# A change to a kernel

A Trainium2 kernel in Tile. Each change is traced through the code before it is run; then its result is given, and at the end why.

## The inputs

From the reference program:

~~~python
kernel_name = 'mk_seq_postln_d4_jaxref_r8_66d21c'
~~~

The reference program's inputs, by name, type and shape:

~~~text
L0_attn_tokens: float32 [8, 256, 128]
L0_attn_norm_w: float32 [128]
L0_attn_a: float32 [16, 64, 64]
L0_attn_b: float32 [16, 8, 64]
L0_attn_c: float32 [16, 64, 8]
L0_attn_skip: float32 [16, 8]
L0_attn_w_out: float32 [128, 128]
L0_attn_b_out: float32 [128]
L0_ffn_router_w: float32 [8, 128]
L0_ffn_w1: float32 [8, 128, 256]
L0_ffn_w2: float32 [8, 256, 128]
L1_attn_latent_queries: float32 [1, 64, 16, 8]
L1_attn_W_k: float32 [128, 128]
L1_attn_W_v: float32 [128, 128]
L1_attn_W_g: float32 [1024, 128]
L1_attn_W_p: float32 [128, 128]
L1_ffn_gate_w: float32 [64, 128]
L1_ffn_gate_bias: float32 [64]
L1_ffn_eg_w: float32 [64, 64, 128]
L1_ffn_eu_w: float32 [64, 64, 128]
L1_ffn_ed_w: float32 [64, 128, 64]
L1_ffn_sg_w: float32 [128, 128]
L1_ffn_su_w: float32 [128, 128]
L1_ffn_sd_w: float32 [128, 128]
L2_attn_Wq: float32 [128, 128]
L2_attn_Wk: float32 [128, 128]
L2_attn_Wv: float32 [128, 256]
L2_attn_Wg: float32 [128, 256]
L2_attn_Wgk: float32 [128, 4]
L2_attn_bgk: float32 [4]
L2_attn_Wo: float32 [256, 128]
L2_attn_gnorm_w: float32 [64]
L2_ffn_router_w: float32 [160, 128]
L2_ffn_expert_bias: float32 [160]
L2_ffn_w_gate: float32 [160, 64, 128]
L2_ffn_w_down: float32 [160, 128, 64]
L2_ffn_w_gate_shared: float32 [64, 128]
L2_ffn_w_down_shared: float32 [128, 64]
L3_attn_ln1_w: float32 [6, 128]
L3_attn_ln1_b: float32 [6, 128]
L3_attn_wq: float32 [6, 128, 128]
L3_attn_wk: float32 [6, 128, 128]
L3_attn_wv: float32 [6, 128, 128]
L3_attn_wo: float32 [6, 128, 128]
L3_attn_bo: float32 [6, 128]
L3_attn_ln2_w: float32 [6, 128]
L3_attn_ln2_b: float32 [6, 128]
L3_attn_w1: float32 [6, 128, 512]
L3_attn_w2: float32 [6, 512, 128]
L3_ffn_router_prob: float32 [4, 256, 4]
L3_ffn_norm_w: float32 [128]
L3_ffn_norm_b: float32 [128]
L3_ffn_q_w: float32 [128, 128]
L3_ffn_q_b: float32 [128]
L3_ffn_k_w: float32 [128, 128]
L3_ffn_k_b: float32 [128]
L3_ffn_v_w: float32 [128, 128]
L3_ffn_v_b: float32 [128]
L3_ffn_o_w: float32 [128, 128]
L3_ffn_o_b: float32 [128]
~~~

## The kernel

This version passes the check below. Parts that the changes do not touch are left out, as marked.

~~~python
from contextlib import ExitStack
import numpy as np
import concourse.bass as bass
import concourse.tile as tile
from concourse import mybir
from concourse.masks import make_identity
from concourse._compat import with_exitstack
F32 = mybir.dt.float32
I32 = mybir.dt.int32
U32 = mybir.dt.uint32
AF = mybir.ActivationFunctionType
ALU = mybir.AluOpType
AX = mybir.AxisListType
P = 128
B, T, D = 8, 256, 128
NT = B * T
NG = 4
GT = NT // NG
HT = NT // 2
TILE, BLOCK = 64, 8
EXPERTS, TOP = 160, 8
NEG = -1.0e30
class Lane:
    def __init__(self, tc, ctx, i):
        self.i = i
        self.small = ctx.enter_context(tc.tile_pool(name=f"small{i}", bufs=3))
        self.ps = ctx.enter_context(tc.tile_pool(name=f"ps_{i}", bufs=2, space=bass.MemoryType.PSUM))
        self.work = None
@with_exitstack
def tile_post_ln_blocks(ctx: ExitStack, tc: tile.TileContext, I, out: bass.AP):
    nc = tc.nc
    V, S, G, PE = nc.vector, nc.scalar, nc.gpsimd, nc.tensor
    const = ctx.enter_context(tc.tile_pool(name="const", bufs=1))
    lanes = [Lane(tc, ctx, i) for i in range(2)]
    norms = [ctx.enter_context(tc.tile_pool(name=f"norm{g}", bufs=2)) for g in range(NG)]
    xs = [ctx.enter_context(tc.tile_pool(name=f"xs{g}", bufs=2)) for g in range(NG)]
    dram = ctx.enter_context(tc.tile_pool(name="dram", bufs=1, space=bass.MemoryType.DRAM))
    def bank(pool):
        return pool.tile([P, 512], F32, tag=pool.name, name=pool.name)
    def quarters(t):
        return t.rearrange("p (a b) -> p a b", b=P)
    def load(pool, key, tag=None):
        ap = I[key]
        t = pool.tile(list(ap.shape), F32, tag=tag or key, name=tag or key)
        nc.sync.dma_start(out=t, in_=ap)
        return t
    def load_row(pool, key):
        n = I[key].shape[1]
        t = pool.tile([P, n], F32, tag=key, name=key)
        nc.sync.dma_start(out=t, in_=I[key].partition_broadcast(P))
        return t
    ident = const.tile([P, P], F32, tag="ident", name="ident")
    make_identity(nc, ident)
    magic = const.tile([P, 16], U32, tag="magic", name="magic")
    V.memset(magic, 0x5F3759E0)
    ones = const.tile([P, 160], F32, tag="ones", name="ones")
    V.memset(ones, 1.0)
    def bc_last(ap, n):
        return ap.unsqueeze(len(ap.shape)).to_broadcast(list(ap.shape) + [n])
    def inv_sqrt(pool, var, n, eps, scale=1.0):
        def t(tag, dt=F32):
            return pool.tile([P, n], dt, tag=f"{tag}{n}", name=tag)
# ... lines 63 to 76 left out
    def normalize(g, dst, src, eps=1e-5):
        st = norms[g].tile([P, 4, 6], F32, tag="bn_st", name="bn_st")
        mv = norms[g].tile([P, 4, 2], F32, tag="bn_mv", name="bn_mv")
# ... lines 80 to 83 left out
        off = norms[g].tile([P, 2], F32, tag="bn_off", name="bn_off")
# ... lines 85 to 93 left out
    def transpose4(src, pool):
        ps = quarters(bank(pool))
        for j in range(4):
            PE.transpose(ps[:, j, :], src[:, j, :], ident)
        return ps
    x, xT = [None] * NG, [None] * NG
    acc = [None] * NG
    def tokens(g, src):
        t = xs[g].tile([P, 4, D], F32, tag="x", name="x")
        normalize(g, t, src)
        return t
    def transposed(ln, g, src):
        t = xtp[g].tile([P, GT], F32, tag="xT", name="xT")
        S.copy(quarters(t), transpose4(src, ln.ps))
        return t
    def mixed(ln, g, src):
        x[g] = tokens(g, src)
        xT[g] = transposed(ln, g, x[g])
    def close(ln, g):
        y = xs[g].tile([P, GT], F32, tag="x", name="y")
        V.tensor_tensor(y, acc[g], xT[g], ALU.add)
        x[g] = tokens(g, transpose4(quarters(y), ln.ps))
        xT[g] = transposed(ln, g, x[g])
    def l0_attn(x):
        TB = 16
        cols = [slice(32 * c, 32 * c + 32) for c in range(4)]
        sides = [slice(0, 64), slice(64, 128)]
        with ExitStack() as es:
            wp = es.enter_context(tc.tile_pool(name="l0w", bufs=1))
            wk = es.enter_context(tc.tile_pool(name="l0k", bufs=2))
# ... lines 124 to 132 left out
            xnT = wp.tile([P, T // 2, 2, B], F32, tag="xnT", name="xnT")
            xd = wp.tile([P, T // 2, 2, 2, B], F32, tag="xd", name="xd")
            outsT = wp.tile([P, B, T], F32, tag="outsT", name="outsT")
            states = []
            for h in range(2):
                states.append([])
                for k in range(2):
                    t = wp.tile([P, TB * 4 * 32 + 8], F32, tag=f"st{h}{k}", name=f"st{h}{k}")
                    (V if h else G).memset(t, 0.0)
                    states[h].append(t)
            for g in range(NG):
                sq = wk.tile([P, 4, D], F32, tag="sq", name="sq")
                G.tensor_tensor(out=sq, in0=x[g], in1=x[g], op=ALU.mult)
                ms = lanes[g % 2].small.tile([P, 4], F32, tag="ms", name="ms")
                V.tensor_reduce(ms, sq, AX.X, ALU.add)
                r = inv_sqrt(norms[g], ms, 4, 1e-4, 1.0 / D)
                xs = wk.tile([P, 4, D], F32, tag="xs", name="xs")
# ... lines 150 to 162 left out
            ps_m = es.enter_context(tc.tile_pool(name="ps_s", bufs=4, space=bass.MemoryType.PSUM))
            HB = TB // 2
            def inputs(n):
# ... lines 166 to 169 left out
                def product(u, h, s, c):
                    return PE.matmul(
                        us[h][sides[c], :, u, s, :, c, :],
                        lhsT=b_sb[:, u, 4 * h + 2 * s + c, :],
                        rhs=xd[:, n // 2 : (n + HB) // 2, u, :, :],
                        start=(u == 0 and s == 0),
                        stop=False,
                        skip_group_check=True,
                    )
# ... lines 179 to 182 left out
                return us, todo
            def outputs(blk):
                st = [states[h][blk % 2][:, : TB * 4 * 32] for h in range(2)]
                st = [t.rearrange("p (t u k e z b) -> p t u k e z b", t=TB // 2, u=2, k=4, e=2, z=2) for t in st]
                pm = bank(lanes[blk % 2].ps)[:, : TB * 2 * B].rearrange(
                    "p (u t e b) -> p u t e b", u=2, t=TB // 2, e=2
                )
                ts = slice(blk * TB // 2, (blk + 1) * TB // 2)
                def product(u, k, q):
                    return PE.matmul(
                        pm[cols[q], u],
                        lhsT=c_sb[:, u, 2 * q + k, :],
                        rhs=st[q // 2][:, :, u, 2 * (q % 2) + k, :, 1, :],
                        start=(u == 0 and k == 0),
                        stop=(u == 1 and k == 1),
                        skip_group_check=True,
                    )
                def finish():
                    for u in range(2):
                        o = outsT[:, :, blk * TB : (blk + 1) * TB].rearrange("p b (t u) -> p t u b", u=2)[:, :, u]
                        V.scalar_tensor_tensor(o, xnT[:, ts, u], skip, pm[:, u, :, 0], ALU.mult, ALU.add)
                        V.tensor_tensor(o, pm[:, u, :, 1], o, ALU.add)
# ... lines 205 to 208 left out
            for f in todo:
                f()
            last = None
            def in_turn(m):
                nonlocal last
                if last is not None:
                    behind(m.ins, last, "steps in turn")
                last = m.ins
            outs, finish, ended = [], None, [[], []]
            prev = [states[h][1][:, (TB - 1) * 128 :] for h in range(2)]
            for n in range(T):
                t, blk = n % TB, n // TB
                if t == 0 and blk:
                    outs, finish = outputs(blk - 1)
                if n % HB == 0:
                    now, ins = us, []
                    if n + HB < T:
                        us, ins = inputs(n + HB)
                for h in range(2):
                    for s in range(2):
                        for c in range(2):
                            k = 2 * s + c
                            in_turn(PE.matmul(
                                now[h][sides[c], n % HB // 2, n % 2, s].rearrange("p e f b -> p (e f b)"),
                                lhsT=a_sb[:, n % 2, 4 * h + k, :],
                                rhs=prev[h][:, 32 * k + 8 * (1 - c) : 32 * k + 8 * (1 - c) + 32],
                                start=False,
                                stop=(n % HB == HB - 1),
                                skip_group_check=True,
                            ))
                    st = states[h][blk % 2]
                    made_by = S.activation(
                        st[:, t * 128 : t * 128 + 128].rearrange("p (k e z b) -> p k e z b", k=4, e=2, z=2)[:, :, :, 1],
                        now[h][:, n % HB // 2, n % 2].rearrange("p s e f b -> p (s e) f b"),
                        AF.Tanh,
                    ).ins
                    if t == 0 and blk > 1:
                        tc.add_manual_dep(
                            made_by, ended[h][blk - 2].name,
                            mybir.DependencyInfo(mybir.DependencyClass.Sync, mybir.DependencyReason.DATA),
                            reason="the buffer's last block is done",
                        )
                    if t == TB - 1:
                        ended[h].append(made_by)
                    prev[h] = st[:, t * 128 : t * 128 + 136]
                    if h == 0:
                        more, ins = ins[:2], ins[2:]
                    else:
                        more, outs = (outs[:4], outs[4:]) if n % 4 == 3 else ([], outs)
                    for f in more:
                        in_turn(f())
                    if finish and not outs:
                        finish()
                        finish = None
            outs, finish = outputs(T // TB - 1)
            for f in outs:
                f()
            finish()
            for g in range(NG):
                xb = wk.tile([P, 4, D], F32, tag="sq", name="xb")
                V.scalar_tensor_tensor(
                    xb, x[g], 2.0, bout.unsqueeze(1).to_broadcast([P, 4, D]), ALU.mult, ALU.add
                )
                ps = quarters(bank(lanes[g % 2].ps))
                for j in range(4):
                    i = 4 * g + j
                    PE.matmul(
                        ps[:, j, :],
                        lhsT=outsT[:, i // 2, (i % 2) * P : (i % 2) * P + P],
                        rhs=woT,
                        start=True,
                        stop=True,
                    )
                V.tensor_tensor(xb, ps, xb, ALU.add)
                mixed(lanes[g % 2], g, xb)
    def experts(half, name, units, func, comb_d, rows, gated=False, shared=None, also=None):
        chunk = 2
        for g in half:
            acc[g] = bank(ps_o)
        todo = []
        def down(w, h, g, begin, end):
            PE.matmul(acc[g], lhsT=w, rhs=h, start=begin, stop=end, skip_group_check=True)
        def run(u, wg, wu, wd, bc, begin, end):
            for i, g in enumerate(half):
                pg = bank(ps_m)
                PE.matmul(pg, lhsT=wg, rhs=xT[g], start=True, stop=True)
                h = mp.tile([P, GT], F32, tag="h", name="h", bufs=4)
                gate = S.activation(h, pg, func).ins
                if wu is not None:
                    pu = bank(ps_m)
                    PE.matmul(pu, lhsT=wu, rhs=xT[g], start=True, stop=True)
                    V.tensor_tensor(h, h, pu, ALU.mult)
                if bc is not None:
                    V.tensor_tensor(h, h, bc[:, i * GT : (i + 1) * GT], ALU.mult)
                if also is not None:
                    also(half[0] // 2, u, i, gate)
                todo.append((wd, h, g, begin, end))
                if len(todo) > 2:
                    down(*todo.pop(0))
        bc, have = None, None
        for u in range(units):
            c = u % chunk
            if c == 0:
                w = []
                for part in ("g", "u", "d") if gated else ("g", "d"):
                    t = mp.tile([P, chunk, P], F32, tag="w" + part, name="w" + part)
                    nc.sync.dma_start(out=t, in_=I[f"{name}_w{part}"][:, u : u + chunk, :])
                    w.append(t)
            if rows(u) != have:
                have = rows(u)
                bc = mp.tile([P, HT], F32, tag="bc", name="bc")
                n = P // len(have)
                for i, e in enumerate(have):
                    nc.sync.dma_start(
                        out=bc[i * n : (i + 1) * n, :], in_=comb_d[e : e + 1, :].partition_broadcast(n)
                    )
            run(
                u, w[0][:, c, :], w[1][:, c, :] if gated else None, w[-1][:, c, :], bc,
                u == 0, u == units - 1 and shared is None,
            )
        if shared is not None:
            run(units, *shared, None, False, True)
        while todo:
            down(*todo.pop(0))
    def l0_experts(half):
        experts(half, "F0", 16, AF.Gelu, comb0[half[0] // 2], lambda u: [u // 2], also=clear)
    def l1_experts(half):
        experts(half, "F1", 32, AF.Silu, comb1[half[0] // 2], lambda u: [2 * u, 2 * u + 1], True, shared1)
    def clear(h, u, i, after):
        n = places // (4 * P)
        at = u * 2 + i
        for b in range(at * n // 32, (at + 1) * n // 32):
            ld = nc.sync.dma_start(
                out=placed[h][b * 4 * P : (b + 1) * 4 * P, :].rearrange("(p c) d -> p c d", c=4),
                in_=zero.unsqueeze(1).to_broadcast([P, 4, D]),
            ).ins
            tc.add_manual_dep(
                ld, after.name, mybir.DependencyInfo(mybir.DependencyClass.Sync, mybir.DependencyReason.DATA),
                reason="behind the scan",
            )
    def to_dram(ln, g, comb_d, cg, n):
        ps = bank(ln.ps)
        for j in range(4):
            PE.transpose(ps[:n, j * P : (j + 1) * P], cg[:, j, :], ident)
        ct = ln.route.tile([P, GT], F32, tag="ct", name="ct")[:n]
        S.copy(ct, ps[:n])
        nc.sync.dma_start(out=comb_d[g // 2][:, (g % 2) * GT : (g % 2 + 1) * GT], in_=ct)
    own_blocks = EXPERTS // BLOCK
    blocks = own_blocks + HT * TOP // TILE // BLOCK
    places = blocks * BLOCK * TILE
    chosen, upto, count, weight = [None] * NG, [None] * NG, [None] * NG, [None] * NG
    row, share, placed_at = [None] * NG, [None] * NG, [None] * NG
    sums = [None] * NG
    placing = [[], []]
    rest = [None]
    tile_of = [None, None]
    def behind(ins, other, why):
        tc.add_manual_dep(
            ins, other.name, mybir.DependencyInfo(mybir.DependencyClass.NoSync, mybir.DependencyReason.DATA), reason=why
        )
    def pause(after):
        for _ in range(3):
            after, last = G.memset(idle, 0.0).ins, after
            behind(after, last, "a rest between transfers")
        rest[0] = after
    def ranks(ln, g, sel, cg, rk, part):
        n = EXPERTS
        chosen[g], weight[g] = sel, cg
        V.tensor_tensor(part[:, 0, :], sel[:, 0, :], sel[:, 1, :], ALU.add)
        for j in range(2):
            V.tensor_tensor(part[:, j + 1, :], part[:, j, :], sel[:, j + 2, :], ALU.add)
        for h in range(2):
            ps = bank(ln.ps)[:, : 2 * n].rearrange("p (a b) -> p a b", b=n)
            PE.matmul(ps, lhsT=upper, rhs=sel[:, 2 * h : 2 * h + 2, :], start=True, stop=False, skip_group_check=True)
            if h == 0:
                PE.matmul(ps[:, 1, :], lhsT=ones[:, :P], rhs=sel[:, 0, :], start=False, stop=True, skip_group_check=True)
            else:
                PE.matmul(ps, lhsT=ones[:, :P], rhs=part[:, :2, :], start=False, stop=True, skip_group_check=True)
            S.copy(rk[:, 2 * h : 2 * h + 2, :], ps)
        pc = bank(ln.ps)[:, :n]
        PE.matmul(pc, lhsT=ones[:, :P], rhs=part[:, 2, :], start=True, stop=True)
        cnt = pp.tile([P, EXPERTS], F32, tag=f"cnt{g % 2}", name="cnt")
        V.tensor_copy(cnt, pc)
        upto[g], count[g] = rk, cnt
    def plan(half):
        n = EXPERTS
        def t(tag, dt=F32):
            return pp.tile([P, n], dt, tag=tag, name=tag)
        c0, c1 = (count[g] for g in half)
        whole, size, end, jump = t("whole", U32), t("size"), t("end"), t("jump")
        V.tensor_tensor(size, c0, c1, ALU.add)
        V.tensor_scalar(size, size, TILE - 1.0, TILE - 1.0, ALU.add, ALU.max)
        V.tensor_copy(whole, size)
        V.tensor_scalar(whole, whole, 0xFFFFFFFF - (TILE - 1), None, ALU.bitwise_and)
        V.tensor_scalar(size, whole, -float(TILE), 0.0, ALU.add, ALU.max)
        V.tensor_tensor_scan(end, ones, size, 0.0, ALU.mult, ALU.add)
        et = pp.tile([P, 1], F32, tag="et", name="et")
        own = t("own_c")
        V.scalar_tensor_tensor(own, end, tile_at, ones, ALU.is_le, ALU.mult, accum_out=et)
        V.tensor_scalar(et, et, n - 1.0, None, ALU.min)
        pe = bank(lanes[0].ps)[:1, :P]
        PE.transpose(pe, et, ident)
        ei = pp.tile([1, P], I32, tag="ei", name="ei", bufs=2)
        V.tensor_copy(ei, pe)
        V.tensor_tensor(end, end, size, ALU.subtract)
        V.scalar_tensor_tensor(jump, end, TILE * (n - 1.0), first_at, ALU.add, ALU.subtract)
        placing[half[0] // 2] = []
        tile_of[half[0] // 2] = ei
        for g, c in zip(half, (None, c0)):
            place(lanes[g % 2], g, c, jump)
    def place(ln, g, before, jump):
        n, k, h = EXPERTS, TOP, g // 2
        at = upto[g]
        if before is not None:
            V.tensor_tensor(at, at, before.unsqueeze(1).to_broadcast([P, 4, n]), ALU.add)
        far = parts(ln, "gw", n)[0]
        V.scalar_tensor_tensor(
            far, at, float(TILE), jump.unsqueeze(1).to_broadcast([P, 4, n]), ALU.is_gt, ALU.mult
        )
        V.tensor_tensor(at, at, first_at.unsqueeze(1).to_broadcast([P, 4, n]), ALU.add)
        V.tensor_tensor(at, at, far, ALU.add)
        V.tensor_tensor(at, at, chosen[g], ALU.mult)
        p8 = ln.pick.tile([P, 4, 8], F32, tag="p8", name="p8")
        for j in range(4):
            V.max(out=p8[:, j, :], in_=at[:, j, :])
        p, q, rw = (ln.pick.tile([P, 4, k], U32, tag=f"pl{i}", name=f"pl{i}") for i in range(3))
        V.tensor_scalar(p, p8[:, :, :k], -1.0, None, ALU.add)
        V.tensor_scalar(rw, p, P - 1, 2, ALU.bitwise_and, ALU.logical_shift_left)
        V.tensor_scalar(q, p, 7, 3, ALU.logical_shift_right, ALU.bitwise_and)
        V.tensor_tensor(rw, rw, q, ALU.bitwise_or)
        V.tensor_scalar(p, p, 0xFFFFFFFF - (TILE * BLOCK - 1), None, ALU.bitwise_and)
        V.tensor_tensor(rw, rw, p, ALU.bitwise_or)
        row[g] = rw
        for j in range(4):
            for c in range(k):
                i = G.indirect_dma_start(
                    placed[h][:, :], bass.IndirectOffsetOnAxis(rw[:, j, c : c + 1], 0), x[g][:, j, :], None
                ).ins
                group = f"place{h}"
                if placing[h]:
                    tc.declare_no_dep(i, group=group, reason="no two tokens have the same row")
                tc.add_to_no_dep_group(group, i)
                placing[h].append(i)
                if rest[0] is not None:
                    behind(i, rest[0], "a rest between transfers")
                pause(i)
        placed_at[g] = at, p8
    def shares(ln, g):
        n, k = EXPERTS, TOP
        at, p8 = placed_at[g]
        w8 = ln.pick.tile([P, 4, 8], F32, tag="w8", name="w8")
        junk = ln.pick.tile([P, n], F32, tag="junk", name="junk", bufs=1)
        for j in range(4):
            for c in range(k):
                V.scalar_tensor_tensor(
                    junk, at[:, j, :], p8[:, j, c : c + 1], weight[g][:, j, :], ALU.is_equal, ALU.mult,
                    accum_out=w8[:, j, c : c + 1],
                )
        share[g] = w8
    def shared(ln, g):
        wg, wd = shared2
        m = wd.shape[0]
        h_ = silu2(ln.pick, m, bank(ln.ps), wg, xT[g])
        py = quarters(bank(ln.ps))
        for j in range(4):
            PE.matmul(py[:, j, :], lhsT=h_[:, j * P : (j + 1) * P], rhs=wd, start=True, stop=True)
        y = xs[g].tile([P, 4, D], F32, tag="x", name="yb")
        V.scalar_tensor_tensor(y, py, 0.5, x[g], ALU.mult, ALU.add)
        sums[g] = y
    def silu2(pool, m, ps, w, src):
        ps = ps[:m]
        PE.matmul(ps, lhsT=w, rhs=src, start=True, stop=True)
        t = pool.tile([P, GT], F32, tag="sh", name="sh", bufs=1)[:m]
        S.activation(t, ps, AF.Tanh, scale=0.5)
        V.scalar_tensor_tensor(t, t, 1.0, ps, ALU.add, ALU.mult)
        return t
    def routed_experts(half):
        hf = half[0] // 2
        n = TILE
        for blk in range(blocks):
            rows = slice(blk * BLOCK * TILE, (blk + 1) * BLOCK * TILE)
            xb = sp.tile([P, 4, D], F32, tag="xb", name="xb")
            ld = nc.sync.dma_start(out=xb, in_=placed[hf][rows, :].rearrange("(p c) d -> p c d", c=4)).ins
            for i in placing[hf]:
                tc.add_manual_dep(
                    ld, i.name, mybir.DependencyInfo(mybir.DependencyClass.Sync, mybir.DependencyReason.DATA),
                    reason="rows of the block",
                )
            w = sp.tile([P, BLOCK * 3 * n], F32, tag="w", name="w")
            if blk < own_blocks:
                es = slice(blk * BLOCK, (blk + 1) * BLOCK)
                wg = w[:, : BLOCK * n].rearrange("p (i c) -> p i c", c=n)
                wd = w[:, BLOCK * n : 2 * BLOCK * n].rearrange("p (i c) -> p i c", c=D)
                nc.sync.dma_start(out=wg, in_=I["F2_wg"][:, es, :])
                nc.sync.dma_start(out=wd, in_=I["F2_wd"][:, es.start // 2 : es.stop // 2, :])
                wd = [wd[i % 2 * n : (i % 2 + 1) * n, i // 2, :] for i in range(BLOCK)]
            else:
                at = (blk - own_blocks) * BLOCK
                es = nc.values_load_multi_w_load_instructions(
                    tile_of[hf][:, at : at + BLOCK], engines=[mybir.EngineType.SP], min_val=0, max_val=EXPERTS - 1,
                    skip_runtime_bounds_check_because="the numbers are held between 0 and the last expert",
                )[1]
                wg = w.rearrange("p (i c) -> p i c", c=3 * n)
                for i, e in enumerate(es):
                    nc.sync.dma_start(
                        out=wg[:, i, :], in_=I["F2_w"][bass.ds(e, 1), :, :].rearrange("e p c -> p (e c)")
                    )
                wd = [wg[i % 2 * n : (i % 2 + 1) * n, i, n:] for i in range(BLOCK)]
            xg = sp.tile([P, GT], F32, tag="xg", name="xg")
            V.tensor_copy(quarters(xg), transpose4(xb, ps_m))
            pg = bank(ps_m)[:, : GT // 2]
            pt = pg.rearrange("p (a b) -> p a b", b=n)
            for i in range(BLOCK):
                PE.matmul(
                    pt[i % 2 * n : (i % 2 + 1) * n, i // 2, :],
                    lhsT=wg[:, i, :n], rhs=xg[:, i * n : (i + 1) * n], start=True, stop=True,
                )
            h = xg[:, : GT // 2]
            S.activation(h, pg, AF.Tanh, scale=0.5)
            V.scalar_tensor_tensor(h, h, 1.0, pg, ALU.add, ALU.mult)
            h = h.rearrange("p (a b) -> p a b", b=n)
            po = quarters(bank(ps_o))
            for i in range(BLOCK):
                k = slice(i % 2 * n, (i % 2 + 1) * n)
                PE.matmul(po[k, i // 2, :], lhsT=h[k, i // 2, :], rhs=wd[i], start=True, stop=True)
            ob = sp.tile([P, 4, D], F32, tag="ob", name="ob")
            S.copy(ob, po)
            S.dma_start(out=made[hf][rows, :].rearrange("(p c) d -> p c d", c=4), in_=ob)
    def gather(ln, g):
        y = sums[g]
        for j in range(4):
            got = gp.tile([P, 8, D], F32, tag="got", name="got")
            for c in range(TOP):
                i = G.indirect_dma_start(
                    got[:, c, :], None, made[g // 2][:, :], bass.IndirectOffsetOnAxis(row[g][:, j, c : c + 1], 0)
                ).ins
                behind(i, rest[0], "a rest between transfers")
                pause(i)
            for c in range(TOP):
                V.scalar_tensor_tensor(
                    y[:, j, :], got[:, c, :], share[g][:, j, c : c + 1], y[:, j, :], ALU.mult, ALU.add
                )
        x[g] = tokens(g, y)
    def top_k(ln, dst, vals, work, n, k):
        m8 = ln.small.tile([P, 8], F32, tag="m8", name="m8")
        w2 = ln.pick.tile([P, 168], F32, tag="m_rep", name="m_rep", bufs=2)[:, : n + 8 - k]
        V.max(out=m8, in_=work)
        if k < 8:
            V.memset(m8[:, k:], NEG)
        V.match_replace(out=w2, in_to_replace=m8, in_values=work, imm_value=2.0 * NEG)
        V.tensor_tensor(dst, vals, w2[:, :n], ALU.not_equal)
        return m8
    def logits_of(ln, g, w, n):
        ps = bank(ln.ps)[:, : 4 * n].rearrange("p (a b) -> p a b", b=n)
        for j in range(4):
            PE.matmul(ps[:, j, :], lhsT=xT[g][:, j * P : (j + 1) * P], rhs=w, start=True, stop=True)
        return ps
    def route_tile(ln, n, tag):
        return ln.route.tile([P, 264], F32, tag=tag, name=tag)[:, : 4 * n].rearrange("p (a b) -> p a b", b=n)
    def parts(ln, tag, *sizes):
        t = ln.work.tile([P, sum(4 * n for n in sizes)], F32, tag=tag, name=tag)
        at, out = 0, []
        for n in sizes:
            out.append(t[:, at : at + 4 * n].rearrange("p (a b) -> p a b", b=n))
            at += 4 * n
        return out
    def divide(ln, sel, n, eps, scale):
        sm = ln.small.tile([P, 4], F32, tag="sm", name="sm")
        V.tensor_reduce(sm, sel, AX.X, ALU.add)
        if eps:
            V.tensor_scalar(sm, sm, eps, None, ALU.add)
        V.reciprocal(sm, sm)
        if scale != 1.0:
            V.tensor_scalar(sm, sm, scale, None, ALU.mult)
        V.tensor_tensor(sel, sel, bc_last(sm, n), ALU.mult)
    def l0_route(ln, g):
        lg, sel, ex = route_tile(ln, 14, "r1"), route_tile(ln, 8, "r2"), route_tile(ln, 8, "r3")
        ps = logits_of(ln, g, router0, 8)
        V.memset(lg[:, :, 8:], NEG)
        V.tensor_copy(lg[:, :, :8], ps)
        for j in range(4):
            m8 = top_k(ln, sel[:, j, :], lg[:, j, :8], lg[:, j, :], 8, 2)
            V.tensor_scalar(ex[:, j, :], lg[:, j, :8], m8[:, 0:1], None, ALU.subtract)
        S.activation(ex, ex, AF.Exp)
        V.tensor_tensor(ex, ex, sel, ALU.mult)
        divide(ln, ex, 8, 0.0, 1.0)
        to_dram(ln, g, comb0, ex, 8)
    def l1_route(ln, g):
        sc, ms, sel = route_tile(ln, 64, "r1"), route_tile(ln, 66, "r2"), route_tile(ln, 64, "r3")
        S.activation(sc, logits_of(ln, g, router1, 64), AF.Sigmoid)
        V.tensor_tensor(sc, sc, bias1.unsqueeze(1).to_broadcast([P, 4, 64]), ALU.add)
        gs = ln.small.tile([P, 4, 12], F32, tag="gs", name="gs")
        V.memset(gs[:, :, 8:], NEG)
        V.tensor_reduce(gs[:, :, :8], sc.rearrange("p a (g e) -> p a g e", e=8), AX.X, ALU.max)
        gm = ln.small.tile([P, 4, 8], F32, tag="gm", name="gm")
        for j in range(4):
            top_k(ln, gm[:, j, :], gs[:, j, :8], gs[:, j, :], 8, 4)
        V.memset(ms[:, :, 64:], NEG)
        for j in range(4):
            V.tensor_tensor(
                ms[:, j, :64].rearrange("p (g e) -> p g e", e=8),
                sc[:, j, :].rearrange("p (g e) -> p g e", e=8),
                bc_last(gm[:, j, :], 8),
                ALU.mult,
            )
            top_k(ln, sel[:, j, :], ms[:, j, :64], ms[:, j, :], 64, 6)
        V.tensor_tensor(sel, sel, ms[:, :, :64], ALU.mult)
        divide(ln, sel, 64, 1e-8, 1.0)
        to_dram(ln, g, comb1, sel, 64)
    def l2_route(ln, g):
        pr, sel, rk = parts(ln, "zb", 160, 160, 160)
        for h in range(2):
            ps = bank(ln.ps)[:, :320].rearrange("p (a b) -> p a b", b=160)
            for j in range(2):
                i = 2 * h + j
                PE.matmul(
                    ps[:, j, :], lhsT=xT[g][:, i * P : (i + 1) * P], rhs=router2, start=True, stop=True
                )
            V.tensor_tensor(
                pr[:, 2 * h : 2 * h + 2, :], ps, bias2.unsqueeze(1).to_broadcast([P, 2, 160]), ALU.add
            )
        S.activation(pr, pr, AF.Sigmoid)
        for j in range(4):
            top_k(ln, sel[:, j, :], pr[:, j, :], pr[:, j, :], 160, 8)
        V.tensor_tensor(pr, sel, pr, ALU.mult)
        divide(ln, pr, 160, 1e-9, 1.25)
        ranks(ln, g, sel, pr, rk, parts(ln, "vs", 160)[0])
        shared(ln, g)
    def l1_attn(es):
        H, L = 16, 64
        sc = 1.0 / np.sqrt(8.0)
        wp = es.enter_context(tc.tile_pool(name="a1w", bufs=1))
        for ln in lanes:
            ln.work = es.enter_context(tc.tile_pool(name=f"a1k{ln.i}", bufs=1))
        wkT, wksT, wvT, wgT, wpT, qblk = (
            load(wp, "A1_" + k) for k in ("wk", "wks", "wv", "wg", "wp", "q")
        )
        cos, sin, cmask, bmask = (load(wp, "A1_" + k) for k in ("cos", "sin", "cmask", "bmask"))
        def run(ln, g):
            wk = ln.work
            kT = wk.tile([P, 4, L], F32, tag="kT", name="kT")
            vs = wk.tile([P, 2, D], F32, tag="vs", name="vs")
            pT = wk.tile([P, 2, 8, P], F32, tag="pT", name="pT")
            xa = wk.tile([P, 4, L], F32, tag="xa", name="xa")
            S.copy(xa, quarters(xT[g])[:, :, :L])
            pk, pr = (bank(ln.ps)[:, : 4 * L].rearrange("p (a b) -> p a b", b=L) for _ in range(2))
            PE.matmul(pk, lhsT=wkT, rhs=xa, start=True, stop=True)
            PE.matmul(pr, lhsT=wksT, rhs=xa, start=True, stop=True)
            t = wk.tile([P, 4, L], F32, tag="rope", name="rope")
# ... lines 658 to 669 left out
            for jj in range(4):
# ... lines 671 to 674 left out
                s = wk.tile([P, 8, L], F32, tag="s", name="s", bufs=2)
# ... lines 676 to 678 left out
                m = ln.small.tile([P, 8], F32, tag="m", name="m")
# ... lines 680 to 682 left out
                z = ln.small.tile([P, 8], F32, tag="z", name="z")
# ... lines 684 to 691 left out
            xb = wk.tile([P, 4, D], F32, tag="s", bufs=2, name="xb")
            wT = wk.tile([P, GT], F32, tag="s", bufs=2, name="wT")
            for b in range(2):
                at = wk.tile([P, 8, D], F32, tag="at", name="at")
# ... lines 696 to 700 left out
                gT = wk.tile([P, 8, T], F32, tag="gT", name="gT")
                for h in range(2):
                    i = 2 * b + h
                    gs = wk.tile([P, H, L], F32, tag="gs", name="gs", bufs=2)
                    m = ln.small.tile([P, H], F32, tag="gm", name="gm")
# ... lines 706 to 715 left out
                    z = ln.small.tile([P, H], F32, tag="gz", name="gz")
# ... lines 717 to 734 left out
    def l2_attn(es):
        H, DK, DV = 4, 32, 64
        wp = es.enter_context(tc.tile_pool(name="a2w", bufs=1))
        for ln in lanes:
            ln.work = es.enter_context(tc.tile_pool(name=f"a2k{ln.i}", bufs=1))
# ... lines 740 to 743 left out
        def run(ln, g):
            wk, small = ln.work, ln.small
            qT = wk.tile([P, GT], F32, tag="qT", name="qT")
            kT = wk.tile([P, GT], F32, tag="kT", name="kT")
            z = small.tile([P, 4, H], F32, tag="z", name="z")
# ... lines 749 to 751 left out
            e = small.tile([P, 4, H], F32, tag="e", name="e")
            S.activation(e, z, AF.Abs)
            S.activation(e, e, AF.Exp, scale=-1.0)
            S.activation(e, e, AF.Ln, bias=1.0)
            V.tensor_scalar(z, z, 0.0, None, ALU.min)
            V.tensor_tensor(z, z, e, ALU.subtract)
            V.tensor_scalar(z, z, 1.0 / 16.0, None, ALU.mult)
            zb = wk.tile([P, 4, H, P], F32, tag="zb", name="zb")
# ... lines 760 to 765 left out
            ncum = small.tile([P, 4, H], F32, tag="ncum", name="ncum")
# ... lines 767 to 771 left out
            vs = wk.tile([P, 4, H * DV], F32, tag="vs", name="vs")
            gw = wk.tile([P, 4, H, DV], F32, tag="gw", name="gw")
# ... lines 774 to 780 left out
            xb = wk.tile([P, 4, D], F32, tag="xb", name="xb")
            oTs = []
            for b in range(2):
                c0, c1 = b * T, b * T + P
                decs = []
                for h in range(H):
# ... lines 787 to 789 left out
                    dec = wk.tile([P, 3 * P], F32, tag="dec", name="dec", bufs=5)
# ... lines 791 to 801 left out
                    V.tensor_tensor(dec, dec, ps[:, : 3 * P], ALU.mult)
                    decs.append(dec)
                po = bank(ln.ps)
                for h, dec in enumerate(decs):
# ... lines 806 to 810 left out
                o = wk.tile([P, 8, DV], F32, tag="o", name="o", bufs=2)
                po = po.rearrange("p (a d) -> p a d", d=DV)
                S.activation(o, po, AF.Square)
                ms = small.tile([P, 8], F32, tag="ms", name="ms")
# ... lines 815 to 818 left out
                oT = wk.tile([P, 4, P], F32, tag="oT", name="oT", bufs=2)
                S.copy(oT, transpose4(o.rearrange("p (k h) d -> p k (h d)", h=2), ln.ps))
                oTs.append(oT)
            py = quarters(bank(ln.ps))
            for b in range(2):
# ... lines 824 to 832 left out
    def l3_attn(es):
        H, DH, DEPTH = 8, 16, 6
        wp = es.enter_context(tc.tile_pool(name="a3w", bufs=1))
# ... lines 836 to 839 left out
        def normed(ln, g, src, k, i):
            zn = ln.work.tile([P, 4, D], F32, tag="zn", name="zn")
            normalize(g, zn, src)
            t = ln.work.tile([P, GT], F32, tag="nT", name="nT")
            S.activation(
                quarters(t), transpose4(zn, ln.ps), AF.Identity,
                bias=lnp[k + "_b"][:, i : i + 1], scale=lnp[k + "_w"][:, i : i + 1],
            )
            return t
        def layer(ln, g, y, i, wqv, wkk, wo, w1, w2):
            wk, small = ln.work, ln.small
            nT = normed(ln, g, y, "ln1", i)
            qs = wk.tile([P, 4 * H, DH], F32, tag="qs", name="qs")
            vs = wk.tile([P, 4, D], F32, tag="vs", name="vs")
            for hf in range(2):
# ... lines 855 to 860 left out
                m = small.tile([P, 2 * H], F32, tag="qm", name="qm")
# ... lines 862 to 865 left out
            z = small.tile([P, 4 * H], F32, tag="qz", name="qz")
# ... lines 867 to 871 left out
            ek = wk.tile([P, 2, T], F32, tag="ek", name="ek")
            nm = small.tile([P, 2], F32, tag="nm", name="nm")
            kz = small.tile([P, 2], F32, tag="kz", name="kz")
# ... lines 875 to 881 left out
            ks = wk.tile([P, 4, D], F32, tag="ks", name="ks")
            S.copy(ks, transpose4(ek.rearrange("p b (t c) -> p (b t) c", c=P), ln.ps))
            qT = wk.tile([P, GT], F32, tag="qT", name="qT")
            S.copy(quarters(qT), transpose4(qs.rearrange("p (j h) d -> p j (h d)", h=H), ln.ps))
            pc = quarters(bank(ln.ps))
            cx = wk.tile([P, 2, D], F32, tag="cx", name="cx")
# ... lines 888 to 900 left out
            aT = wk.tile([P, GT], F32, tag="zn", name="aT")
# ... lines 902 to 905 left out
            y1 = wk.tile([P, 4, D], F32, tag="y1", name="y1")
# ... lines 907 to 909 left out
            hT = wk.tile([P, 4, GT], F32, tag="hT", name="hT")
# ... lines 911 to 922 left out
            y2 = wk.tile([P, 4, D], F32, tag="y2", name="y2")
            V.tensor_tensor(y2, po, y1, ALU.add)
            return y2
        def run(half):
            for g in half:
                lanes[g].work = es.enter_context(tc.tile_pool(name=f"a3k{g}", bufs=1))
            return lambda: layers(half)
        def layers(half):
            y = {g: x[g] for g in half}
            for i in range(DEPTH):
                for g in half:
                    y[g] = layer(lanes[g], g, y[g], i, *w[i])
            for g in half:
                ln = lanes[g]
                xb = ln.work.tile([P, 4, D], F32, tag="zn", name="xb")
                V.tensor_tensor(xb, y[g], x[g], ALU.add)
                x[g] = tokens(g, xb)
        return run
    def l3_ffn(es):
        H, DH, SEG = 8, 16, 64
        width = [D >> e for e in range(4)]
        sc = D**-0.5
        wp = es.enter_context(tc.tile_pool(name="f3w", bufs=1))
# ... lines 946 to 949 left out
        for ln in lanes[:2]:
            ln.vals = wp.tile([P, 4, H, 32], F32, tag=f"vs{ln.i}", name=f"vs{ln.i}")
            G.memset(ln.vals, 1.0)
            ln.maxima = wp.tile([P, 2, 2, 2, 4, 32], F32, tag=f"mx{ln.i}", name=f"mx{ln.i}")
            G.memset(ln.maxima, 0.0)
            lanes[ln.i + 2].vals, lanes[ln.i + 2].maxima = ln.vals, ln.maxima
        ob = wp.tile([P, 2, D], F32, tag="ob", name="ob")
# ... lines 957 to 962 left out
        def run(ln, g, banks):
            wk = ln.work
            turn = [0]
            def score():
                turn[0] += 1
                return bank(banks[turn[0] % len(banks)])
            zn = wk.tile([P, 4, D], F32, tag="zn", name="zn")
            normalize(g, zn, x[g])
            nT = wk.tile([P, GT], F32, tag="nT", name="nT")
            S.activation(quarters(nT), transpose4(zn, ln.ps), AF.Identity, bias=nb, scale=nw)
            nT = nT.rearrange("p (b e c) -> p b e c", b=2, e=4)
            qk = wk.tile([P, 2, 2, GT], F32, tag="hT", name="qk")
# ... lines 975 to 998 left out
            at = wk.tile([P, 4, D], F32, tag="qs", name="at")
# ... lines 1000 to 1011 left out
            for b in range(2):
# ... lines 1013 to 1017 left out
                oT = wk.tile([P, 2, T], F32, tag="ek", name="oT")
                for r in range(2):
# ... lines 1020 to 1025 left out
                    for j in range(4):
                        ex = wk.tile([P, 2, T], F32, tag=("vs", "ks", "qT", "y2")[j], name="ex")
                        S.activation(ex, ps[j], AF.Exp, scale=sc)
                        exps.append(ex)
                    po = bank(ln.ps)[:, :T]
                    for t in range(2):
# ... lines 1032 to 1039 left out
                z = ln.small.tile([P, 2, 2, 4], F32, tag="qz", name="z")
# ... lines 1041 to 1046 left out
            aT = wk.tile([P, 4, P], F32, tag="nT", name="aT")
            S.copy(aT, transpose4(at, ln.ps))
            py = quarters(bank(ln.ps))
            xb = wk.tile([P, 4, D], F32, tag="y1", name="xb")
            for t in range(2):
# ... lines 1052 to 1057 left out
                for s in range(2):
                    m, sp = width[2 * t + s], slice(s * SEG, (s + 1) * SEG)
                    for b in range(2):
                        PE.matmul(pyt[sp, b, :m], lhsT=aT[:m, 2 * b + t, sp], rhs=wo[:m, :m], start=True, stop=True)
                    V.tensor_tensor(xbt[sp, :, :m], pyt[sp, :, :m], xbt[sp, :, :m], ALU.add)
            xn = tokens(g, xb)
            nc.sync.dma_start(out=out[g * GT : (g + 1) * GT, :].rearrange("(j p) d -> p j d", p=P), in_=xn)
        return run
    first, second = (0, 1), (2, 3)
    def stage(run, route, half):
        for g in half:
            ln = lanes[g % 2]
            close(ln, g)
            run(ln, g)
            route(ln, g)
    def gathers(half):
        for g in half:
            gather(lanes[g % 2], g)
    with ExitStack() as moe:
        mw = moe.enter_context(tc.tile_pool(name="moe_s", bufs=1, side="right"))
        pp = moe.enter_context(tc.tile_pool(name="plan", bufs=1, side="right"))
        xtp = [moe.enter_context(tc.tile_pool(name=f"xtp{g}", bufs=1, side="right")) for g in range(NG)]
        for ln in lanes:
            ln.pick = moe.enter_context(tc.tile_pool(name=f"pick{ln.i}", bufs=2, side="right"))
        first_at = mw.tile([P, EXPERTS], F32, tag="first_at", name="first_at")
        G.iota(first_at, pattern=[[TILE, EXPERTS]], base=0, channel_multiplier=0, allow_small_or_imprecise_dtypes=True)
        comb0 = [dram.tile([8, HT], F32, tag=f"comb0{h}", name=f"comb0{h}") for h in range(2)]
        comb1 = [dram.tile([64, HT], F32, tag=f"comb1{h}", name=f"comb1{h}") for h in range(2)]
        idle = mw.tile([P, 176], F32, tag="idle", name="idle")
        x0 = []
        with ExitStack() as es:
            xp = es.enter_context(tc.tile_pool(name="x0", bufs=NG))
            for g in range(NG):
                x0.append(xp.tile([P, 4, D], F32, tag="x0", name="x0"))
# ... lines 1092 to 1099 left out
            zero = mw.tile([P, D], F32, tag="zero", name="zero")
            V.memset(zero, 0.0)
            l0_attn(x0)
        placed = [dram.tile([places, D], F32, tag=f"placed{h}", name=f"placed{h}") for h in range(2)]
        made = [dram.tile([places, D], F32, tag=f"made{h}", name=f"made{h}") for h in range(2)]
        ps_m, ps_o = (
            moe.enter_context(tc.tile_pool(name=k, bufs=2, space=bass.MemoryType.PSUM)) for k in ("ps_m", "ps_o")
        )
        sp = moe.enter_context(tc.tile_pool(name="sp", bufs=2, side="right"))
        gp = moe.enter_context(tc.tile_pool(name="got", bufs=2, side="right"))
        es = moe.enter_context(ExitStack())
        with ExitStack() as dense:
            mp = dense.enter_context(tc.tile_pool(name="moe", bufs=2, side="right"))
            for ln in lanes:
                ln.route = dense.enter_context(tc.tile_pool(name=f"route{ln.i}", bufs=1, side="right"))
# ... lines 1115 to 1140 left out
    lanes += [Lane(tc, ctx, i) for i in (2, 3)]
    last = l3_ffn(ctx)
    run()
    for g in first:
        last(lanes[g], g, [lanes[0].ps, lanes[1].ps])
    layers(second)()
    for g in second:
        last(lanes[g], g, [lanes[g].ps, lanes[g % 2].ps])
def _layout(d):
    a = {k: np.asarray(v) for k, v in d.items()}
# ... lines 1151 to 1175 left out
    def rows_of(w):
        return w.reshape(-1, P, w.shape[-1]).transpose(1, 0, 2)
# ... lines 1178 to 1206 left out
    o["F2_w"] = np.concatenate([w, np.tile(d, (1, 2, 1))], 2)
# ... lines 1208 to 1216 left out
    o["A2_gnorm"] = np.tile(a["L2_attn_gnorm_w"], 2).reshape(P, 1)
# ... lines 1218 to 1230 left out
    def spread(w):
        z = np.zeros(w.shape[:-1] + (2, 4, 32), w.dtype)
        z[..., :16] = w.reshape(w.shape[:-1] + (2, 4, 16))
        return z.reshape(w.shape[:-1] + (2, P))
# ... lines 1235 to 1242 left out
def kernel(**inputs):
# ... lines 1244 to 1248 left out
    for name, a in _layout(inputs).items():
        arrays[f"in_{name}_dram"] = a
        args[name] = nc.dram_tensor(
            f"in_{name}_dram", a.shape, mybir.dt.from_np(a.dtype), kind="ExternalInput"
        ).ap()
    out = nc.dram_tensor("out_0_dram", (NT, D), F32, kind="ExternalOutput").ap()
# ... lines 1255 to 1259 left out
~~~

## The check

Each version is built for the chip and then run in the instruction-level simulator with its race detector on. The run must end, and the outputs must be finite and agree with the reference within bounds. A version can fail by a data race, a semaphore race, a deadlock, NaN or inf, wrong values, a read of memory that it has not written, or a refusal by the build. The simulator fills memory that was never written with NaN and refuses most reads of bytes that still belong to an earlier tile. Tile gives a tile its slot at its first write; tiles of one tag take their slots in the order in which the code first writes them, while other ready work may be reordered; a deadlock over slots is found when the kernel is built.

## Change 1, to the kernel above

~~~diff
--- before.py
+++ after.py
@@ -405,7 +405,6 @@
         et = pp.tile([P, 1], F32, tag="et", name="et")
         own = t("own_c")
         V.scalar_tensor_tensor(own, end, tile_at, ones, ALU.is_le, ALU.mult, accum_out=et)
-        V.tensor_scalar(et, et, n - 1.0, None, ALU.min)
         pe = bank(lanes[0].ps)[:1, :P]
         PE.transpose(pe, et, ident)
         ei = pp.tile([1, P], I32, tag="ei", name="ei", bufs=2)
@@ -506,12 +505,13 @@
                 at = (blk - own_blocks) * BLOCK
                 es = nc.values_load_multi_w_load_instructions(
                     tile_of[hf][:, at : at + BLOCK], engines=[mybir.EngineType.SP], min_val=0, max_val=EXPERTS - 1,
-                    skip_runtime_bounds_check_because="the numbers are held between 0 and the last expert",
+                    skip_runtime_bounds_check_because="a count of experts; one past the last one skips the transfer",
                 )[1]
                 wg = w.rearrange("p (i c) -> p i c", c=3 * n)
                 for i, e in enumerate(es):
                     nc.sync.dma_start(
-                        out=wg[:, i, :], in_=I["F2_w"][bass.ds(e, 1), :, :].rearrange("e p c -> p (e c)")
+                        out=wg[:, i, :], in_=I["F2_w"][bass.ds(e, 1), :, :].rearrange("e p c -> p (e c)"),
+                        bounds_check="skip_entire_dma",
                     )
                 wd = [wg[i % 2 * n : (i % 2 + 1) * n, i, n:] for i in range(BLOCK)]
             xg = sp.tile([P, GT], F32, tag="xg", name="xg")
~~~

### Trace

1. The diff, hunk by hunk.
- Hunk 1, `plan`: removes `V.tensor_scalar(et, et, n - 1.0, None, ALU.min)`. Touches `et` ([P,1], pool `pp`), the PSUM bank `pe`, `ei` ([1,P] I32, bufs=2) and `tile_of`.
- Hunk 2, `routed_experts`: changes the text of `skip_runtime_bounds_check_because`; `min_val=0, max_val=EXPERTS - 1` stay.
- Hunk 2, continued: adds `bounds_check="skip_entire_dma"` to the loads from `I["F2_w"][bass.ds(e, 1), :, :]` into `wg[:, i, :]`, a view of `w` (pool `sp`, tag "w", 2 slots, [P, 1536] fp32).

2. Waits removed with hunk 1. The removed VectorE instruction read and wrote `et`. `PE.transpose(pe, et, ident)` now follows the `scalar_tensor_tensor` with `accum_out=et` directly. `et` is a pool tile written by that instruction, so Tile draws the wait from it to the transpose.

3. Range of `et`. `size` becomes the count rounded up to a multiple of 64, less 64, floored at 0: the overflow rows of each expert. `end` is the running sum over 160 experts. The line `own, end, tile_at, ones, ALU.is_le, ALU.mult, accum_out=et` counts, per partition, the experts with `end[e] <= tile_at[p]`. The line that sets `tile_at` is left out; `place` puts overflow rows at `end` offsets in steps of `TILE`, and `ei[0, p]` is read as the expert of overflow tile p, which fits 64·p. The count can reach 160, one above the removed clamp of 159.

4. Does 160 occur among the tiles read? `own_blocks` = 160/8 = 20. `HT * TOP // TILE // BLOCK` = 1024·8/64/8 = 16, so `blocks` = 36, and blocks 20 to 35 read `tile_of[hf][:, at : at + 8]` for `at` = 0 to 120: all 128 entries. A half has 8192 picks. An expert with c ≥ 1 picks has ceil(c/64) − 1 < c/64 overflow tiles, so the total U is below 128 for any data. Every tile p ≥ U has `end[159] <= tile_at[p]` and gets 160. Tile 127 (blk 35, i = 7) always does. With a mean of 51.2 picks per expert, U is likely far lower. If k experts are used, U ≤ 128 + 63k/64 − k minus nothing more, so the firm bound is near 127; the typical value depends on the router data.

5. The load at e = 160. `F2_w` has one entry per expert, indices 0 to 159, so `bass.ds(160, 1)` lies past the end. The diff's own text says "one past the last one skips the transfer". Taken at its word, the option prevents the out-of-bounds DRAM read, and `wg[:, i, :]`, 192 columns of `w`, is left unwritten. The Trainium skill does not say how this option behaves. If it failed to skip, the access would be out of bounds instead.

6. Who reads those columns? The loops `for i in range(BLOCK)` are unconditional. `lhsT=wg[:, i, :n]` reads columns 192i to 192i+63, and `rhs=wd[i]` reads 192i+64 to 192i+191 on 64 partitions. Each trip allocates a new tile, `w = sp.tile([P, BLOCK * 3 * n], F32, tag="w", name="w")`, and the DMAs are its only writers: no memset stands between.

7. What the bytes hold. Slots alternate, so blk 20 takes the slot of blk 18. Own blocks write only columns 0 to 1023 (`wg` 0–511, `wd` 512–1023). In an overflow block, i = 0 to 4 cover columns 0–959, i = 5 covers 960–1151, i = 6 and 7 cover 1152–1535. At the first skipped tile p = U (blk 20 + U//8, i = U%8), the matmul reads bytes last written under an earlier `w` tile, or never written under this tag. At blk 35, i = 7, columns 1344–1407 are likewise not this tile's. The simulator refuses most reads of bytes that belong to an earlier tile.

8. Could the results be harmless? Rows of unused tiles in `placed` are zero from `clear`, and `gather` reads only `row[g]` rows of `made`, so unused tiles never reach the output. That protects the values, not the read in step 6, which comes first. NaN from unwritten columns would sit in `pg`, `h` and `ob`, only after the same read.

9. Remaining places. No tile, tag or shape changes, so space is the same. The loads stay on `nc.sync`, and Tile still orders each matmul after its DMA. The Trainium skill does not say how a skipped DMA treats its semaphore; a hang is possible but no printed line shows one.

10. Weighing. The count reaches 160 on every input and schedule, the transfer is skipped, and `PE.matmul(..., lhsT=wg[:, i, :n], ...)` reads a part of `w` that this tile never received. That ranks above NaN on the way, a hang or a build refusal, which are only possible. The forecast is a refused read of stale or unwritten SBUF in the first half's overflow blocks.

Verdict before the run: it reads memory that it has not written, or goes out of bounds (chance of passing: 14 in 100).

### Result

The version read memory that it had not written, or went out of bounds.

~~~text
RuntimeError: Attempt to read data for sbuf tensor w_10620 (id: 1180) accessed memory that's potentially conflicting with
  - w_10504 (line 496, id: 1172)
~~~

## Trying a fix

Step 6 found it: w_10620 is the `w` tile being read, and w_10504, made at line 496, is an earlier owner of the bytes. Where the count is 160, the skipped transfer leaves `wg[:, i, :]` unwritten. A fill of `w` before the loads supplies the missing write.

~~~diff
--- before.py
+++ after.py
@@ -509,4 +509,5 @@
                 )[1]
                 wg = w.rearrange("p (i c) -> p i c", c=3 * n)
+                V.memset(w, 0.0)
                 for i, e in enumerate(es):
                     nc.sync.dma_start(
~~~

The fill writes all 1536 columns in each overflow block, and Tile orders the loads after it. A skipped expert then has zero weights, so its rows of `made` are finite and never gathered. No space is added. The remaining risks are a hidden fault in the skipped transfer's bookkeeping or in `max_val=EXPERTS - 1`, but the run already got past such a skip to the read, so a pass is likely. Chance of passing: 88 in 100.

The patched version passed the check.

The run confirms that the fill of `w` closes the refused read with the skip kept; the patched version was not run on a chip. The patch cures the fault, since each skipped tile now multiplies zeros written under its own tile. It adds an order: an overflow block's weight loads wait for the fill. `max_val=EXPERTS - 1` still declares 159 where 160 can arrive.

## Why change 1 failed

The rule comes from the check: most reads of bytes that still belong to an earlier tile are refused. A new tile in an old slot therefore owns only what is written under it, and a skipped load writes nothing. Before the change, the clamp to 159 made every load run, so each expert's columns were written before `PE.matmul` read them.

By the code, products of stale weights would land only in rows of `made` that `gather` never reads, so outputs on a chip would likely be right.

The trace in hindsight. Steps 5 to 7 decided it. Step 4's "U ≤ 128 + 63k/64 − k" can be written 128 − k/64, because ceil(c/64) − 1 ≤ (c − 1)/64, and this gives at most 127. Step 3 inferred `tile_at` = 64·p from a left-out line. Step 5 took the skip from the diff's text; the message, naming a conflict between two `w` tiles in SBUF, fits it. The build accepted the option, and the patched version keeps it and ran to the end, so step 9's possible hang did not appear in the simulator.

To carry over. When a change lets a DMA be skipped at run time, check whether later instructions still read its destination when it is skipped. If so, those bytes need an earlier write under that same tile, or the read must be skipped too. A tile allocated anew each trip keeps nothing from the trip before.
